# A change to a kernel

A Trainium2 kernel in raw Bass. Each change is traced through the code before it is run; then its result is given, and at the end why.

## The inputs

From the reference program:

~~~python
kernel_name = 'mk_xattn_ffn_d1_seqx_r8_7afb2b'
~~~

The reference program's inputs, by name, type and shape:

~~~text
x: float32 [4, 512, 128]
ctx_1024: float32 [4, 77, 128]
L0_xattn_Wq: float32 [128, 128]
L0_xattn_bq: float32 [128]
L0_xattn_Wk: float32 [128, 128]
L0_xattn_bk: float32 [128]
L0_xattn_Wv: float32 [128, 128]
L0_xattn_bv: float32 [128]
L0_ffn_w1: float32 [8, 512, 128]
L0_ffn_w2: float32 [8, 128, 256]
L0_ffn_router_w: float32 [8, 128]
~~~

## The kernel

This version passes the check below. Parts that the changes do not touch are left out, as marked.

~~~python
import concourse.bass as bass
from concourse import mybir
from contextlib import ExitStack
def xattn_moe_kernel(
    nc: bass.Bass,
    x_rows: bass.AP,
    x_cols: bass.AP,
    first_pack: bass.AP,
    wq_rows: bass.AP,
    later_pack: bass.AP,
    bv_row: bass.AP,
    w1_cols: bass.AP,
    w2_cols: bass.AP,
    out: bass.AP,
):
    fp32 = mybir.dt.float32
    fp32r = mybir.dt.float32r
    bf16 = mybir.dt.bfloat16
    i32 = mybir.dt.int32
    u32 = mybir.dt.uint32
    ALU = mybir.AluOpType
    ACT = mybir.ActivationFunctionType
    AX = mybir.AxisListType
    P = 128
    D = 128
    T = 512
    J = T // P
    B = x_cols.shape[1] // T
    N = B * J
    E = w1_cols.shape[1] // (4 * P)
    F = w2_cols.shape[1] // (E * D) * P
    KEYS = first_pack.shape[1] - D - 2 - E
    XW = D + E
    XV = XW + 1
    SC = KEYS + E
    EPS = 1e-5
    EARLY = 2
    MOST = E * (P - 1)
    NT_ALL = (B * 2 * T + MOST) // P
    NT_EARLY = ((EARLY + 1) * 2 * T + MOST) // P
    NSPARE = NT_ALL - B * 2 * T // P
    AFTER = [EARLY, EARLY + 1, B]
    FULL = [-(-(n * 2 * T - MOST) // P) // 2 * 2 for n in AFTER[:-1]]
    NT = [FULL[0], FULL[1] - FULL[0], NT_ALL - FULL[1]]
    G = len(NT)
    FIRST = [sum(NT[:g]) for g in range(G)]
    NPAIR = [(n + 1) // 2 for n in NT]
    PFIRST = [sum(NPAIR[:g]) for g in range(G)]
    PAIRS = sum(NPAIR)
    NTMAX = max(NT)
    W = D + 1
    CAP = B * T + P
    SPARE_ROW = E * CAP
    ROWS = SPARE_ROW + NSPARE * P
    NOWHERE = float(1 << 20)
    SEG = 2 * E
    def group_of_pair(q):
        return max(g for g in range(G) if q >= PFIRST[g])
    def tiles_of(q):
        g = group_of_pair(q)
        i = q - PFIRST[g]
        return [FIRST[g] + t for t in range(2 * i, min(2 * i + 2, NT[g]))]
    def end_of(q):
        return tiles_of(q)[-1] + 1
    def pair_of(k):
        return next(q for q in range(PAIRS) if k in tiles_of(q))
    NX = 6
    NY = 4
    NSG = 3
    NOB = 10
    W_PACK = 2
    TANH_AT = PFIRST[2] + 2
    EARLY_PAIRS = pair_of(NT_EARLY - 1) + 1
    ctx = ExitStack()
    with ctx, nc.allow_low_precision(reason="sums of whole numbers below 2**24, kept as integers"):
        def sb(name, shape, dt=fp32):
            return ctx.enter_context(nc.sbuf_tensor(name, shape, dt))
        def sem(name):
            return ctx.enter_context(nc.semaphore(name))
        fpack = sb("fpack", [D, KEYS + D + 2 + E])
        wq = sb("wq", [D, D])
        LP = (B - 1) * KEYS + D + 1 + D
# ... lines 83 to 87 left out
        at = (B - 1) * KEYS
# ... lines 89 to 92 left out
        def context(a, z):
            return fpack[:, a:z] if z <= KEYS else lpack[:, a - KEYS:z - KEYS]
# ... lines 95 to 99 left out
        ident = sb("ident", [P, P])
        centre = sb("centre", [P, P])
        ones = sb("ones", [P, P])
        ones_b = sb("ones_b", [P, P], bf16)
        before_f = sb("before_f", [P, P])
        before_b = sb("before_b", [P, P], bf16)
        half_neg = sb("half_neg", [P, J])
        zeros = sb("zeros", [P, NSPARE * W])
        iota_e = sb("iota_e", [P, E])
        iota_t = sb("iota_t", [P, NTMAX])
        iota_row = sb("iota_row", [P, NTMAX])
        under = sb("under", [P, SEG, SEG])
        weight = sb("weight", [P, SEG])
        act_warm = sb("act_warm", [P, 1])
        wq_mean = sb("wq_mean", [D, 1])
        wq_scaled = sb("wq_scaled", [D, D])
        wq_c = sb("wq_c", [D, D])
        bq_rep = sb("bq_rep", [D, P])
        bv_rep = sb("bv_rep", [D, KEYS])
# ... lines 119 to 151 left out
        left = sb("left", [P, G - 1, E])
# ... lines 153 to 160 left out
        n_seg = sb("n_seg", [P, SEG])
        r_seg = sb("r_seg", [P, SEG])
        ahead_p = sb("ahead_p", [P, G, SEG, SEG])
        ahead = sb("ahead", [P, G, SEG])
        end = sb("end", [P, G, SEG])
        off = sb("off", [P, G, SEG + 1])
        gap = sb("gap", [P, G, SEG])
        ge = sb("ge", [P, G, NTMAX, SEG])
        ge_w = sb("ge_w", [P, NTMAX, SEG])
        gap_p = sb("gap_p", [P, G, NTMAX, SEG])
        gap_s = sb("gap_s", [P, G, NTMAX])
        tab_e = sb("tab_e", [P, G * NTMAX], i32)
        tab_r = sb("tab_r", [P, G * NTMAX], i32)
        dist = sb("dist", [P, N, E])
        dist_r = sb("dist_r", [P, N, E])
        tanh_h = sb("tanh_h", [P, N, E])
        den = sb("den", [P, N, E])
        rden = sb("rden", [P, N, E])
        prob = sb("prob", [P, N, E])
# ... lines 180 to 192 left out
        part2 = sb("part2", [P, N, D])
        res = sb("res", [P, B, J, D])
        x_sorted = nc.dram_tensor("x_sorted", (ROWS, W), fp32).ap()
        y_tok = nc.dram_tensor("y_tok", (2 * N * P, D), fp32).ap()
        bank = [ctx.enter_context(nc.psum_tensor(f"bank{i}", [P, T], fp32)) for i in range(8)]
        h_ps, xT_ps, yT_ps, o_ps = bank[0:2], bank[2], bank[3], bank[4]
        k_ps, w_ps, m_ps, cb_ps = bank[0], bank[1], bank[2], bank[3]
        eT_ps, av_ps, v_ps = bank[6], bank[7], bank[7]
        def sc_of(b):
            return bank[(5, 4, 0, 5)[b]]
        def av_of(b, j):
            return av_ps[:, j * XV:(j + 1) * XV] if j < J - 1 else sc_of(b)[:, J * SC:J * SC + XV]
        def v_of(i):
            return v_ps[0:KEYS, 0:2 * XW] if i == 0 else w_ps[0:KEYS, P:P + 2 * XW]
        def pos_of(b):
            return sc_of(b)[:, 0:(J + 1) * E].rearrange("p (j e) -> p j e", e=E)
        s_fpack, s_wq, s_lpack, s_bv = sem("s_fpack"), sem("s_wq"), sem("s_lpack"), sem("s_bv")
        s_rows = [sem(f"s_rows{b}") for b in range(B)]
        s_cols = [sem(f"s_cols{b}") for b in range(B)]
        s_w1 = [sem(f"s_w1_{i}") for i in range(E // W_PACK)]
        s_w2 = sem("s_w2")
# ... lines 214 to 217 left out
        s_under0, s_under, s_pad, s_zeros, s_weight0, s_weight, s_homes = (
            sem("s_under0"), sem("s_under"), sem("s_pad"), sem("s_zeros"), sem("s_weight0"), sem("s_weight"),
            sem("s_homes"))
# ... lines 221 to 224 left out
        s_m_ps, s_m, s_cb_ps, s_cb, s_v_ps, s_v = (
            sem("s_m_ps"), sem("s_m"), sem("s_cb_ps"), sem("s_cb"), sem("s_v_ps"), sem("s_v"))
# ... lines 227 to 231 left out
        s_eT_ps, s_eT, s_av, s_x2 = sem("s_eT_ps"), sem("s_eT"), sem("s_av"), sem("s_x2")
        s_st2, s_mv2, s_veps2, s_rstd2, s_nb2, s_xn_v, s_xn_a = (
            sem("s_st2"), sem("s_mv2"), sem("s_veps2"), sem("s_rstd2"), sem("s_nb2"), sem("s_xn_v"), sem("s_xn_a"))
        s_srt, s_sel, s_pick, s_pos, s_slote, s_row0, s_slotp, s_slots = (
            sem("s_srt"), sem("s_sel"), sem("s_pick"), sem("s_pos"), sem("s_slote"), sem("s_row0"), sem("s_slotp"),
            sem("s_slots"))
        s_full, s_rest, s_fillr, s_rowtab, s_tabe, s_tabr = (
            sem("s_full"), sem("s_rest"), sem("s_fillr"), sem("s_rowtab"), sem("s_tabe"), sem("s_tabr"))
        s_scat = [sem(f"s_scat{b}") for b in range(B)]
        s_dist, s_distr, s_tanh, s_den, s_rden, s_prob, s_psum, s_rpsum, s_comb = (
            sem("s_dist"), sem("s_distr"), sem("s_tanh"), sem("s_den"), sem("s_rden"), sem("s_prob"), sem("s_psum"),
            sem("s_rpsum"), sem("s_comb"))
        s_xt = [sem(f"s_xt{i}") for i in range(NX)]
        s_xT_ps, s_xh, s_xl, s_h, s_sg, s_y = (
            sem("s_xT_ps"), sem("s_xh"), sem("s_xl"), sem("s_h"), sem("s_sg"), sem("s_y"))
        s_yT_ps, s_yT, s_o, s_ob = sem("s_yT_ps"), sem("s_yT"), sem("s_o"), sem("s_ob")
# ... lines 248 to 251 left out
        def loaded(q):
            return 16 * sum(len(tiles_of(p)) for p in range(q % NX, q + 1, NX))
        def back(q_end, i):
            return 16 * sum(len(tiles_of(q)) for q in range(q_end) if q % NOB == i)
        block = ctx.enter_context(nc.Block())
        KEY_PARTS = [(0, KEYS), (KEYS, B * KEYS)]
        def bcast(ap, n):
            return ap.unsqueeze(2).to_broadcast([ap.shape[0], ap.shape[1], n])
        def load_results(eng, b, q_end):
# ... lines 261 to 266 left out
        def _(sp):
            def load_rows(b):
                sp.dma_start(x[:, b * J:(b + 1) * J, 0:D],
                             x_rows[:, b * J * D:(b + 1) * J * D].rearrange("p (j d) -> p j d", d=D)
                             ).then_inc(s_rows[b], 16)
            def load_cols(b):
                sp.dma_start(xT[:, b, :], x_cols[:, b * T:(b + 1) * T]).then_inc(s_cols[b], 16)
            def load_w1(i):
                n = W_PACK * 2 * F
                sp.dma_start(w1_raw[:, i * W_PACK:(i + 1) * W_PACK, :].rearrange("p e f -> p (e f)"),
                             w1_cols[:, i * n:(i + 1) * n]).then_inc(s_w1[i], 16)
            def fill_spare():
                sp.wait_ge(s_zeros, 1)
                sp.dma_start(x_sorted[SPARE_ROW:ROWS, :].rearrange("(p n) d -> p (n d)", n=NSPARE), zeros[:]
                             ).then_inc(s_spare, 16)
            def fill_pads(first, n):
                sp.wait_ge(s_fillr, 1)
                for e in range(first, first + n):
                    row = sp.value_load(fill_r[0:1, e:e + 1], min_val=0, max_val=ROWS - P)
                    sp.dma_start(x_sorted[bass.ds(row, P), :], zeros[:, 0:W]).then_inc(s_pads, 16)
            def load_pair(q):
                g = group_of_pair(q)
                if q >= NX:
                    sp.wait_ge(s_xT_ps, q - NX + 1)
                    sp.wait_ge(s_home, q - NX + 1)
                for i, k in enumerate(tiles_of(q)):
                    slot = g * NTMAX + k - FIRST[g]
                    row = sp.value_load(tab_r[0:1, slot:slot + 1], min_val=0, max_val=ROWS - P)
                    sp.dma_start(xt[:, q % NX, i, :], x_sorted[bass.ds(row, P), :]).then_inc(s_xt[q % NX], 16)
            def store_out(b):
                sp.wait_ge(s_res, J * (b + 1))
                sp.dma_start(out[:, b * J * D:(b + 1) * J * D],
                             res[:, b, :, :].rearrange("p j d -> p (j d)")).then_inc(s_out, 16)
            sp.dma_start(fpack[:], first_pack).then_inc(s_fpack, 16)
            sp.dma_start(wq[:], wq_rows).then_inc(s_wq, 16)
            load_rows(0)
            load_cols(0)
            sp.dma_start(lpack[:, 0:LP], later_pack).then_inc(s_lpack, 16)
            sp.dma_start(vb[:, 0:D], bv_row.to_broadcast([KEYS, D])).then_inc(s_bv, 16)
            load_rows(1)
            load_cols(1)
# ... lines 308 to 314 left out
            load_w1(3)
            sp.dma_start(w2[:], w2_cols).then_inc(s_w2, 16)
            fill_spare()
            for g in range(G):
                if g == G - 1:
                    sp.wait_ge(s_spare, 16)
                    sp.wait_ge(s_pads, 16 * E)
                sp.wait_ge(s_tabr, g + 1)
                for b in range(AFTER[g] - (EARLY if g == 0 else 1), AFTER[g]):
                    sp.wait_ge(s_scat[b], 16 * 2 * J)
                for q in range(PFIRST[g], PFIRST[g] + NPAIR[g]):
                    load_pair(q)
                    if g == 1:
                        fill_pads(E - NPAIR[1] + q - PFIRST[1], 1)
# ... lines 329 to 332 left out
            for b in range(B):
                store_out(b)
            sp.wait_ge(s_out, 16 * B)
        @block.gpsimd
        def _(pool):
            nc.gpsimd.memset(ident[:], 0.0).then_inc(s_ident0, 1)
            nc.gpsimd.memset(half_neg[:], -0.5).then_inc(s_half, 1)
            nc.gpsimd.memset(before_f[:], 1.0).then_inc(s_before0, 1)
            pool.wait_ge(s_ident0, 1)
            nc.gpsimd.affine_select(out=ident[:], in_=ident[:], compare_op=ALU.not_equal, fill=1.0, base=0,
                                    pattern=[[-1, P]], channel_multiplier=1).then_inc(s_ident, 1)
            pool.wait_ge(s_before0, 1)
            nc.gpsimd.affine_select(out=before_f[:], in_=before_f[:], compare_op=ALU.is_gt, fill=0.0, base=0,
                                    pattern=[[1, P]], channel_multiplier=-1).then_inc(s_before1, 1)
            nc.gpsimd.memset(v[:, :, XW:XV], 1.0).then_inc(s_vones, 1)
            nc.gpsimd.memset(under[:], 1.0).then_inc(s_under0, 1)
            nc.gpsimd.memset(ones_b[:], 1.0).then_inc(s_onesb, 1)
            nc.gpsimd.memset(pick[:], 0.0).then_inc(s_pad, 1)
            nc.gpsimd.memset(zeros[:], 0.0).then_inc(s_zeros, 1)
            nc.gpsimd.memset(weight[:], 1.0).then_inc(s_weight0, 1)
            pool.wait_ge(s_under0, 1)
            nc.gpsimd.affine_select(out=under[:], in_=under[:], compare_op=ALU.is_gt, fill=0.0, base=0,
                                    pattern=[[1, SEG], [-1, SEG]], channel_multiplier=0).then_inc(s_under, 1)
            pool.wait_ge(s_weight0, 1)
            nc.gpsimd.memset(weight[:].rearrange("p (h e) -> p h e", e=E)[:, :, E - 1:E], 1.0 - E
                             ).then_inc(s_weight, 1)
            nc.gpsimd.iota(iota_e[:], pattern=[[1, E]], base=0, channel_multiplier=0,
                           allow_small_or_imprecise_dtypes=True)
            nc.gpsimd.iota(row0[:, 0, :], pattern=[[CAP, E]], base=0, channel_multiplier=0,
                           allow_small_or_imprecise_dtypes=True)
            nc.gpsimd.iota(row0_127[:], pattern=[[CAP, E]], base=1 - P, channel_multiplier=0,
                           allow_small_or_imprecise_dtypes=True)
            nc.gpsimd.iota(iota_t[:], pattern=[[1, NTMAX]], base=0, channel_multiplier=0,
                           allow_small_or_imprecise_dtypes=True)
            nc.gpsimd.iota(iota_row[:], pattern=[[P, NTMAX]], base=0, channel_multiplier=0,
                           allow_small_or_imprecise_dtypes=True).then_inc(s_iota, 1)
            nc.gpsimd.iota(xn2[:, :, :, D].rearrange("p (b j) c -> p b j c", j=J),
                           pattern=[[2 * J * P, B], [P, J], [J * P, 2]], base=-int(NOWHERE), channel_multiplier=1,
                           allow_small_or_imprecise_dtypes=True).then_inc(s_homes, 1)
            def first_norm(b):
                r = slice(b * J, (b + 1) * J)
                pool.wait_ge(s_mv, J * (b + 1))
                nc.gpsimd.tensor_scalar(veps[:, r], mv[:, r, 1], EPS, None, ALU.add).then_inc(s_veps, 1)
                pool.wait_ge(s_half, 1)
                pool.wait_ge(s_veps, b + 1)
                nc.gpsimd.tensor_tensor(rstd[:, r], veps[:, r], half_neg[:], ALU.pow).then_inc(s_rstd, 1)
            def second_norm(b):
                r = slice(b * J, (b + 1) * J)
                pool.wait_ge(s_mv2, J * (b + 1))
                nc.gpsimd.tensor_scalar(veps2[:, r], mv2[:, r, 1], EPS, None, ALU.add).then_inc(s_veps2, 1)
                pool.wait_ge(s_veps2, b + 1)
                nc.gpsimd.tensor_tensor(rstd2[:, r], veps2[:, r], half_neg[:], ALU.pow).then_inc(s_rstd2, 1)
            def scatter(b, c):
                pool.wait_ge(s_homes, 1)
                pool.wait_ge(s_slots, b + 1)
                for j in range(J):
# ... lines 389 to 393 left out
                    nc.gpsimd.indirect_dma_start(
                        out=x_sorted, out_offset=bass.IndirectOffsetOnAxis(ap=slots[:, b, i:i + 1], axis=0),
                        in_=xn2[:, b * J + j, c, :], in_offset=None,
                        bounds_check=ROWS - 1).then_inc(s_scat[b], 16)
            def send_back(q):
                pool.wait_ge(s_ob, q + 1)
# ... lines 400 to 428 left out
            def move_k(i):
                a, z = KEY_PARTS[i]
                act.wait_ge(s_k_ps, i + 1)
                nc.scalar.activation(kT[:, a:z], k_ps[:, a:z], ACT.Identity, bias=bk).then_inc(s_k, 1)
# ... lines 433 to 438 left out
            def move_cb(i):
                a, z = KEY_PARTS[i]
                act.wait_ge(s_cb_ps, i + 1)
                nc.scalar.activation(cbias[:, a:z], cb_ps[:, a:z], ACT.Copy).then_inc(s_cb, 1)
# ... lines 443 to 453 left out
            def move_eT(b):
                act.wait_ge(s_eT_ps, b + 1)
                nc.scalar.activation(eT[:, b, :], eT_ps[0:KEYS, :], ACT.Copy).then_inc(s_eT, 1)
            def round_w1(e):
                act.wait_ge(s_w1[e // W_PACK], 16)
                at = e * 4 * F
                nc.scalar.activation(w1[:, at:at + 2 * F], w1_raw[:, e, :], ACT.Copy).then_inc(s_w1hi, 1)
# ... lines 461 to 466 left out
            def router_tanh():
                act.wait_ge(s_distr, 1)
                nc.scalar.activation(tanh_h[:], dist_r[:], ACT.Tanh, scale=0.5).then_inc(s_tanh, 1)
# ... lines 470 to 539 left out
        def _(dve):
# ... lines 541 to 559 left out
            def move_wr():
                dve.wait_ge(s_wr_ps, 1)
                nc.vector.tensor_copy(m[:, :, KEYS:SC], w_ps[:, 0:E].unsqueeze(1).to_broadcast([D, B, E])
                                      ).then_inc(s_wr, 1)
            def rep_bv():
                dve.wait_ge(s_lpack, 16)
                nc.vector.tensor_scalar(bv_rep[:], ones[:, 0:KEYS], bv_col, None, ALU.mult).then_inc(s_bvrep, 1)
            def move_u():
                dve.wait_ge(s_u_ps, 2)
                nc.vector.tensor_copy(u_cols, w_ps[:, E:2 * E]).then_inc(s_u, 1)
                nc.vector.tensor_copy(vb[:, D:XW], w_ps[0:KEYS, 2 * E:3 * E]).then_inc(s_bvw, 1)
# ... lines 571 to 586 left out
            def score_max(b):
                dve.wait_ge(s_score, b + 1)
                r = slice(b * J, (b + 1) * J)
                nc.vector.tensor_reduce(nmax[:, r], attn[:, r, :], AX.X, ALU.max, negate=True).then_inc(s_nmax, 1)
            def attend(b):
                dve.wait_ge(s_av, b + 1)
                n = b * J
                sums = av_ps[:, 0:(J - 1) * XV].rearrange("p (j v) -> p j v", v=XV)[:, :, XW:XV]
                nc.vector.reciprocal(rsum[:, n:n + J - 1].unsqueeze(2), sums).then_inc(s_rsum, 1)
                nc.vector.reciprocal(rsum[:, n + J - 1:n + J], av_of(b, J - 1)[:, XW:XV]).then_inc(s_rsum, 1)
                dve.wait_ge(s_rsum, 2 * (b + 1))
                dve.wait_ge(s_xw, b + 1)
                dve.wait_ge(s_rows[b], 16)
                for j in range(J):
                    nc.vector.scalar_tensor_tensor(
                        out=x2[:, n + j, :], in0=av_of(b, j)[:, 0:XW], scalar=rsum[:, n + j:n + j + 1],
                        in1=x[:, n + j, :], op0=ALU.mult, op1=ALU.add).then_inc(s_x2, 1)
# ... lines 604 to 625 left out
            def norm_bias(b):
                r = slice(b * J, (b + 1) * J)
                dve.wait_ge(s_rstd2, b + 1)
                nc.vector.scalar_tensor_tensor(out=nbias2[:, r], in0=mv2[:, r, 0], scalar=-1.0, in1=rstd2[:, r],
                                               op0=ALU.mult, op1=ALU.mult).then_inc(s_nb2, 1)
            def normalise(b):
                dve.wait_ge(s_rstd2, b + 1)
                for n in range(b * J, (b + 1) * J):
                    nc.vector.tensor_scalar(xn2[:, n, :, 0:D], x2[:, n, 0:D].unsqueeze(1).to_broadcast([P, 2, D]), mv2[:, n, 0:1], rstd2[:, n:n + 1],
                                            ALU.subtract, ALU.mult).then_inc(s_xn_v, 1)
            def place(b):
                dve.wait_ge(s_pos, b + 1)
                dve.wait_ge(s_iota, 1)
                if b >= 1:
                    dve.wait_ge(s_row0, b)
                nc.vector.tensor_tensor(slot_e[:, b, :, :], pos_of(b)[:, 0:J, :],
                                        row0[:, b, :].unsqueeze(1).to_broadcast([P, J, E]), ALU.add).then_inc(s_slote, 1)
                nc.vector.tensor_tensor(row0[:, b + 1, :], pos_of(b)[:, J, :], row0[:, b, :], ALU.add
                                        ).then_inc(s_row0, 1)
                dve.wait_ge(s_slote, b + 1)
                nc.vector.tensor_tensor(slot_p[:, b, :, :, :], pick[:, b, :, 0:J, :],
                                        slot_e[:, b, :, :].unsqueeze(1).to_broadcast([P, 2, J, E]),
                                        ALU.mult).then_inc(s_slotp, 1)
                dve.wait_ge(s_slotp, b + 1)
                nc.vector.tensor_reduce(slots[:, b, :].rearrange("p (c j) -> p c j", c=2), slot_p[:, b, :, :, :],
                                        AX.X, ALU.add).then_inc(s_slots, 1)
            def tile_rows(g, n_of, r_of, m):
                n = NT[g]
                done = 9 * g
                dve.wait_ge(s_under, 1)
                nc.vector.tensor_tensor(ahead_p[:, g, 0:m, 0:m], n_of.unsqueeze(1).to_broadcast([P, m, m]),
                                        under[:, 0:m, 0:m], ALU.mult).then_inc(s_rowtab, 1)
                dve.wait_ge(s_rowtab, done + 1)
                nc.vector.tensor_reduce(ahead[:, g, 0:m], ahead_p[:, g, 0:m, 0:m], AX.X, ALU.add).then_inc(s_rowtab, 1)
                dve.wait_ge(s_rowtab, done + 2)
                nc.vector.tensor_tensor(end[:, g, 0:m], ahead[:, g, 0:m], n_of, ALU.add).then_inc(s_rowtab, 1)
                nc.vector.scalar_tensor_tensor(out=off[:, g, 0:m], in0=ahead[:, g, 0:m], scalar=-float(P), in1=r_of,
                                               op0=ALU.mult, op1=ALU.add).then_inc(s_rowtab, 1)
                dve.wait_ge(s_rowtab, done + 4)
                nc.vector.tensor_scalar(off[:, g, m:m + 1], end[:, g, m - 1:m], -float(P), float(SPARE_ROW), ALU.mult,
                                        ALU.add).then_inc(s_rowtab, 1)
                nc.vector.tensor_tensor(ge[:, g, 0:n, 0:m], bcast(iota_t[:, 0:n], m),
                                        end[:, g, 0:m].unsqueeze(1).to_broadcast([P, n, m]), ALU.is_ge
                                        ).then_inc(s_rowtab, 1)
                dve.wait_ge(s_rowtab, done + 5)
                nc.vector.tensor_tensor(gap[:, g, 0:m], off[:, g, 1:m + 1], off[:, g, 0:m], ALU.subtract
                                        ).then_inc(s_rowtab, 1)
                dve.wait_ge(s_rowtab, done + 7)
                nc.vector.tensor_tensor(gap_p[:, g, 0:n, 0:m], ge[:, g, 0:n, 0:m],
                                        gap[:, g, 0:m].unsqueeze(1).to_broadcast([P, n, m]), ALU.mult
                                        ).then_inc(s_rowtab, 1)
                dve.wait_ge(s_rowtab, done + 8)
                nc.vector.tensor_reduce(gap_s[:, g, 0:n], gap_p[:, g, 0:n, 0:m], AX.X, ALU.add).then_inc(s_rowtab, 1)
                dve.wait_ge(s_rowtab, done + 9)
                nc.vector.scalar_tensor_tensor(out=tab_r[:, g * NTMAX:g * NTMAX + n], in0=gap_s[:, g, 0:n],
                                               scalar=off[:, g, 0:1], in1=iota_row[:, 0:n], op0=ALU.add, op1=ALU.add
                                               ).then_inc(s_tabr, 1)
            def full_tiles(g):
                done = 4 * g
                dve.wait_ge(s_row0, AFTER[g])
                nc.vector.tensor_tensor(cnt_i[:, g, :], row0[:, AFTER[g], :], row0[:, 0, :], ALU.subtract
                                        ).then_inc(s_full, 1)
                dve.wait_ge(s_full, done + 1)
                nc.vector.tensor_scalar(full[:, g, :], cnt_i[:, g, :], 7, None, ALU.logical_shift_right
                                        ).then_inc(s_full, 1)
                dve.wait_ge(s_full, done + 2)
                n_of, r_of = full[:, 0, :], row0[:, 0, :]
                if g >= 1:
                    nc.vector.tensor_tensor(n_full[:], full[:, g, :], taken[:, g - 1, :], ALU.subtract
                                            ).then_inc(s_full, 1)
                    nc.vector.scalar_tensor_tensor(out=r_full[:], in0=taken[:, g - 1, :], scalar=float(P),
                                                   in1=row0[:, 0, :], op0=ALU.mult, op1=ALU.add).then_inc(s_full, 1)
                    done = done + 2
                    dve.wait_ge(s_full, done + 2)
                    n_of, r_of = n_full[:], r_full[:]
                tile_rows(g, n_of, r_of, E)
                n = NT[g]
                nc.vector.tensor_reduce(tab_e[:, g * NTMAX:g * NTMAX + n], ge[:, g, 0:n, 0:E], AX.X, ALU.add
                                        ).then_inc(s_tabe, 1)
                nc.vector.tensor_scalar(left[:, g, :], ahead[:, g, 0:E], -1.0, float(n), ALU.mult, ALU.add
                                        ).then_inc(s_full, 1)
                dve.wait_ge(s_full, done + 3)
                if g == 0:
                    nc.vector.scalar_tensor_tensor(out=taken[:, 0, :], in0=left[:, 0, :], scalar=0.0, in1=n_of,
                                                   op0=ALU.max, op1=ALU.min).then_inc(s_full, 1)
                    done = done - 1
                else:
                    nc.vector.tensor_scalar(cnt_up[:], cnt_i[:, g, :], float(P - 1), None, ALU.add).then_inc(s_full, 1)
                    nc.vector.scalar_tensor_tensor(out=new[:, g, :], in0=left[:, g, :], scalar=0.0, in1=n_of,
                                                   op0=ALU.max, op1=ALU.min).then_inc(s_full, 1)
                    dve.wait_ge(s_full, done + 5)
                    nc.vector.tensor_tensor(taken[:, g, :], new[:, g, :], taken[:, g - 1, :], ALU.add
                                            ).then_inc(s_full, 1)
                    done = done + 1
                dve.wait_ge(s_full, done + 5)
            def fill_rows():
                dve.wait_ge(s_row0, B)
                nc.vector.tensor_copy(fill_r[:], row0[:, B, :]).then_inc(s_fillr, 1)
            def rest_sizes():
                dve.wait_ge(s_row0, B)
                nc.vector.tensor_tensor(all_up[:], row0[:, B, :], row0_127[:], ALU.subtract).then_inc(s_rest, 1)
                nc.vector.tensor_scalar(til[:], cnt_up[:], 7, None, ALU.logical_shift_right).then_inc(s_rest, 1)
                dve.wait_ge(s_rest, 2)
                nc.vector.tensor_scalar(til_all[:], all_up[:], 7, None, ALU.logical_shift_right).then_inc(s_rest, 1)
                nc.vector.tensor_tensor(low[:], til[:], taken[:, G - 2, :], ALU.max).then_inc(s_rest, 1)
                dve.wait_ge(s_rest, 4)
                nc.vector.tensor_tensor(n_seg[:, 0:E], low[:], taken[:, G - 2, :], ALU.subtract).then_inc(s_rest, 1)
                nc.vector.tensor_tensor(n_seg[:, E:SEG], til_all[:], low[:], ALU.subtract).then_inc(s_rest, 1)
                nc.vector.scalar_tensor_tensor(out=r_seg[:, 0:E], in0=taken[:, G - 2, :], scalar=float(P),
                                               in1=row0[:, 0, :], op0=ALU.mult, op1=ALU.add).then_inc(s_rest, 1)
                nc.vector.scalar_tensor_tensor(out=r_seg[:, E:SEG], in0=low[:], scalar=float(P), in1=row0[:, 0, :],
                                               op0=ALU.mult, op1=ALU.add).then_inc(s_rest, 1)
            def rest_rows():
                dve.wait_ge(s_rest, 8)
                tile_rows(G - 1, n_seg[:], r_seg[:], SEG)
            def rest_experts():
                n = NT[G - 1]
                at = (G - 1) * NTMAX
                dve.wait_ge(s_rowtab, 9 * G)
                dve.wait_ge(s_weight, 1)
                nc.vector.tensor_tensor(ge_w[:], ge[:, G - 1, :, :], weight[:].unsqueeze(1).to_broadcast([P, n, SEG]),
                                        ALU.mult).then_inc(s_rest, 1)
                dve.wait_ge(s_rest, 9)
                nc.vector.tensor_reduce(tab_e[:, at:at + n], ge_w[:], AX.X, ALU.add).then_inc(s_tabe, 1)
            def split_w1(e):
                dve.wait_ge(s_w1[e // W_PACK], 16)
                dve.wait_ge(s_w1hi, e + 1)
                at = e * 4 * F
                nc.vector.tensor_tensor(w1[:, at + 2 * F:at + 4 * F], w1_raw[:, e, :],
                                        w1[:, at:at + 2 * F].bitcast(fp32), ALU.subtract).then_inc(s_w1lo, 1)
            def weigh_a():
                dve.wait_ge(s_srt, N)
                dve.wait_ge(s_rstd2, B)
                nc.vector.tensor_tensor(dist[:], srt[:], srt[:, :, 0:1].to_broadcast([P, N, E]), ALU.subtract
                                        ).then_inc(s_dist, 1)
                dve.wait_ge(s_dist, 1)
                nc.vector.tensor_tensor(dist_r[:], dist[:], bcast(rstd2[:], E), ALU.mult).then_inc(s_distr, 1)
            def weigh_b():
                dve.wait_ge(s_tanh, 1)
                nc.vector.tensor_scalar(den[:], tanh_h[:], -1.0, 1.0, ALU.mult, ALU.add).then_inc(s_den, 1)
                dve.wait_ge(s_den, 1)
                nc.vector.reciprocal(rden[:], den[:]).then_inc(s_rden, 1)
                dve.wait_ge(s_rden, 1)
                nc.vector.scalar_tensor_tensor(out=prob[:], in0=tanh_h[:], scalar=1.0, in1=rden[:], op0=ALU.add,
                                               op1=ALU.mult).then_inc(s_prob, 1)
                dve.wait_ge(s_prob, 1)
                nc.vector.tensor_reduce(psum_e[:], prob[:], AX.X, ALU.add).then_inc(s_psum, 1)
                dve.wait_ge(s_psum, 1)
                nc.vector.reciprocal(rpsum[:], psum_e[:]).then_inc(s_rpsum, 1)
                dve.wait_ge(s_rpsum, 1)
                nc.vector.tensor_tensor(comb[:], prob[:, :, 0:2], bcast(rpsum[:], 2), ALU.mult).then_inc(s_comb, 1)
            def add_first(b):
                dve.wait_ge(s_ga[b], 16)
# ... lines 779 to 797 left out
            def split_x(q):
                dve.wait_ge(s_xh, q + 1)
                if q >= 2:
                    dve.wait_ge(s_h, end_of(q - 2))
                n = len(tiles_of(q))
                nc.vector.tensor_tensor(xlT[:, q % 2, 0:n, :], xT_ps[:, 0:n * P].rearrange("p (n t) -> p n t", n=n),
                                        xhT[:, q % 2, 0:n, :].bitcast(fp32), ALU.subtract).then_inc(s_xl, 1)
# ... lines 805 to 817 left out
            def find_homes(q):
                t = tiles_of(q)
                n = len(t)
                dve.wait_ge(s_xt[q % NX], loaded(q))
                nc.vector.tensor_scalar(home[:, t[0]:t[0] + n], xt[:, q % NX, 0:n, D], NOWHERE, None, ALU.add
                                        ).then_inc(s_home, 1)
# ... lines 824 to 853 left out
            select(2)
            scores(3)
            score_max(3)
            place(2)
            full_tiles(0)
            split_w1(2)
            norm_bias(2)
            split_w1(3)
            attend(3)
            second_stats(3)
            select(3)
            split_w1(4)
            split_w1(5)
            place(3)
            fill_rows()
            split_w1(6)
            split_w1(7)
            norm_bias(3)
            full_tiles(1)
            split_x(0)
            find_homes(0)
            for q in range(PAIRS + 2):
                if q < PAIRS:
                    for k in tiles_of(q):
                        multiply(k)
                if q + 1 < PAIRS:
                    split_x(q + 1)
                    find_homes(q + 1)
                if q >= 2:
                    move_o(q - 2)
                if q == 0:
                    rest_sizes()
                if q == 1:
                    rest_rows()
                if q == 2:
                    rest_experts()
                if q == TANH_AT - 1:
                    weigh_a()
                if q == TANH_AT + 1:
                    weigh_b()
            combine(0)
            for b in range(1, B):
                combine_scaled(b)
        @block.tensor
        def _(pe):
            def project_keys(i):
                a, z = KEY_PARTS[i]
                if i >= 1:
                    pe.wait_ge(s_k, i)
                nc.tensor.matmul(k_ps[:, a:z], wkT, context(a, z), start=True, stop=True).then_inc(s_k_ps, 1)
            def fold_query(i):
                a, z = KEY_PARTS[i]
                pe.wait_ge(s_k, i + 1)
                if i >= 1:
                    pe.wait_ge(s_m, i)
                nc.tensor.matmul(m_ps[:, a:z], wq_c[:], kT[:, a:z], start=True, stop=True).then_inc(s_m_ps, 1)
                pe.wait_ge(s_bqrep, 1)
                if i >= 1:
                    pe.wait_ge(s_cb, i)
                nc.tensor.matmul(cb_ps[:, a:z], bq_rep[:], kT[:, a:z], start=True, stop=True).then_inc(s_cb_ps, 1)
            def centre_router():
                pe.wait_ge(s_centre, 1)
                nc.tensor.matmul(w_ps[:, 0:E], centre[:], wrT, start=True, stop=True).then_inc(s_wr_ps, 1)
            def route_values():
                pe.wait_ge(s_wr, 1)
                nc.tensor.matmul(w_ps[:, E:2 * E], wv_rows, wr_c, start=True, stop=True).then_inc(s_u_ps, 1)
                pe.wait_ge(s_bvrep, 1)
                nc.tensor.matmul(w_ps[0:KEYS, 2 * E:3 * E], bv_rep[:], wr_c, start=True, stop=True).then_inc(s_u_ps, 1)
# ... lines 922 to 942 left out
            def transpose_attn(b):
                if b >= 1:
                    pe.wait_ge(s_eT, b)
                for j in range(J):
                    pe.wait_ge(s_exp, b * J + j + 1)
                    last = nc.tensor.transpose(eT_ps[0:KEYS, j * P:(j + 1) * P], attn[:, b * J + j, :], ident[:])
                last.then_inc(s_eT_ps, 1)
            def weigh_values(b):
                pe.wait_ge(s_v, b // 2 + 1)
                pe.wait_ge(s_vones, 1)
                pe.wait_ge(s_eT, b + 1)
                pe.wait_ge(s_xw, b + 1)
                if b >= 1:
                    pe.wait_ge(s_x2, J * b)
                for j in range(J):
                    last = nc.tensor.matmul(av_of(b, j), eT[:, b, j * P:(j + 1) * P], v[:, b, :], start=True, stop=True)
                last.then_inc(s_av, 1)
            def count(b):
                pos = pos_of(b)
                pe.wait_ge(s_pick, b + 1)
                pe.wait_ge(s_before, 1)
                pe.wait_ge(s_onesb, 1)
                for c in range(2):
                    nc.tensor.matmul(pos, before_b[:], pick[:, b, c, :, :], start=c == 0, stop=False)
                for j in range(J):
                    for c in range(2):
                        last = nc.tensor.matmul(pos[:, j + 1:J + 1, :], ones_b[:],
                                                pick[:, b, c, j:j + 1, :].to_broadcast([P, J - j, E]), start=False,
                                                stop=j == J - 1 and c == 1)
                last.then_inc(s_pos, 1)
# ... lines 973 to 979 left out
            def expand(q, k, expert):
# ... lines 981 to 990 left out
                pe.wait_ge(s_xl, q + 1)
                nc.tensor.matmul(o, low, w_high, start=False, stop=True).then_inc(s_h, 1)
            def transpose_y(q):
                if q >= 1:
                    pe.wait_ge(s_yT, q)
                for i, k in enumerate(tiles_of(q)):
                    pe.wait_ge(s_y, k + 1)
                    for c in range(2):
                        at = i * F + c * P
                        last = nc.tensor.transpose(yT_ps[:, at:at + P], y[:, k % NY, c * P:(c + 1) * P], ident[:])
                last.then_inc(s_yT_ps, 1)
            def contract(q, experts):
                pe.wait_ge(s_yT, q + 1)
                if q >= 1:
                    pe.wait_ge(s_ob, q)
                for i, k in enumerate(tiles_of(q)):
                    for c in range(2):
                        last = nc.tensor.matmul(o_ps[:, i * D:(i + 1) * D], yT[:, q % 2, i, c * P:(c + 1) * P],
                                                w2[:, bass.ds(experts[k] * (2 * D) + c * D, D)],
                                                start=c == 0, stop=c == 1)
                last.then_inc(s_o, 1)
            pe.wait_ge(s_fpack, 16)
            project_keys(0)
            centre_router()
            pe.wait_ge(s_wqc, 1)
            fold_query(0)
            score(0)
            pe.wait_ge(s_lpack, 16)
# ... lines 1019 to 1030 left out
            count(0)
            transpose_attn(2)
            score(3)
            count(1)
            weigh_values(2)
            count(2)
            transpose_attn(3)
            weigh_values(3)
            count(3)
            experts = {}
            def load_experts(q):
                g = group_of_pair(q)
                pe.wait_ge(s_tabe, g + 1)
                for k in tiles_of(q):
                    slot = g * NTMAX + k - FIRST[g]
                    experts[k] = pe.value_load(tab_e[0:1, slot:slot + 1], min_val=0, max_val=E - 1)
            load_experts(0)
            pe.wait_ge(s_slote, B)
            pe.wait_ge(s_row0, B)
            pe.wait_ge(s_x2, B * J)
            pe.wait_ge(s_w1lo, E)
            pe.wait_ge(s_w2, 16)
# ... lines 1053 to 1058 left out
                if q + 1 < PAIRS:
                    transpose_rows(q + 1)
                if 1 <= q <= PAIRS:
                    transpose_y(q - 1)
                if q >= 2:
                    contract(q - 2, experts)
def kernel(**inputs):
    import numpy as np
    import concourse.bacc as bacc
    from concourse.bass_utils import run_bass_kernel_spmd
    x = np.asarray(inputs["x"])
    context = np.asarray(inputs["ctx_1024"])
    B, T, D = x.shape
    w1 = np.asarray(inputs["L0_ffn_w1"])
    w2 = np.asarray(inputs["L0_ffn_w2"])
    E = w1.shape[0]
    P = 128
    wv = np.asarray(inputs["L0_xattn_Wv"])
    bv = np.asarray(inputs["L0_xattn_bv"])
    tokens = x.reshape(B * T, D)
    arrays = {
        "x_rows": tokens.reshape(B * T // P, P, D).transpose(1, 0, 2).reshape(P, -1),
        "x_cols": tokens.T,
        "first_pack": np.concatenate([context[0].T, np.asarray(inputs["L0_xattn_Wk"]).T,
                                      np.asarray(inputs["L0_xattn_bk"])[:, None],
                                      np.asarray(inputs["L0_xattn_bq"])[:, None],
                                      np.asarray(inputs["L0_ffn_router_w"]).T], axis=1),
        "wq_rows": np.asarray(inputs["L0_xattn_Wq"]),
        "later_pack": np.concatenate([context[1:].reshape(-1, D).T, wv, bv[:, None], wv.T], axis=1),
        "bv_row": bv[None, :],
        "w1_cols": w1.transpose(2, 0, 1).reshape(D, -1),
        "w2_cols": w2.reshape(E, D, 2, P).transpose(3, 0, 2, 1).reshape(P, -1),
    }
    arrays = {name: np.ascontiguousarray(a) for name, a in arrays.items()}
    nc = bacc.Bacc("TRN2", target_bir_lowering=False, num_devices=1)
    args = {name: nc.dram_tensor(name, a.shape, mybir.dt.from_np(a.dtype), kind="ExternalInput").ap()
            for name, a in arrays.items()}
    out = nc.dram_tensor("out", (P, B * T // P * D), mybir.dt.float32, kind="ExternalOutput").ap()
    xattn_moe_kernel(nc, out=out, **args)
    r = run_bass_kernel_spmd(nc, [arrays], core_ids=[0])
    tokens_out = r.results[0]["out"].reshape(P, B * T // P, D).transpose(1, 0, 2)
    return np.ascontiguousarray(tokens_out).reshape(B, T, D)
~~~

## The check

Each version is built for the chip and then run in the instruction-level simulator with its race detector on. The run must end, and the outputs must be finite and agree with the reference within bounds. A version can fail by a data race, a semaphore race, a deadlock, NaN or inf, wrong values, a read of memory that it has not written, or a refusal by the build. The simulator fills memory that was never written with NaN and refuses most reads of bytes that still belong to an earlier tile.

## Change 1, to the kernel above

~~~diff
--- before.py
+++ after.py
@@ -69,6 +69,7 @@
     NSG = 3
     NOB = 10
     W_PACK = 2
+    TABLES_AT = 2
     TANH_AT = PFIRST[2] + 2
     EARLY_PAIRS = pair_of(NT_EARLY - 1) + 1
     ctx = ExitStack()
@@ -106,10 +107,10 @@
         half_neg = sb("half_neg", [P, J])
         zeros = sb("zeros", [P, NSPARE * W])
         iota_e = sb("iota_e", [P, E])
-        iota_t = sb("iota_t", [P, NTMAX])
-        iota_row = sb("iota_row", [P, NTMAX])
+        tile_no = sb("tile_no", [P, 1])
+        tile_row = sb("tile_row", [P, 1])
         under = sb("under", [P, SEG, SEG])
-        weight = sb("weight", [P, SEG])
+        jumps = sb("jumps", [P, G, 2, SEG])
         act_warm = sb("act_warm", [P, 1])
         wq_mean = sb("wq_mean", [D, 1])
         wq_scaled = sb("wq_scaled", [D, D])
@@ -164,13 +165,10 @@
         ahead = sb("ahead", [P, G, SEG])
         end = sb("end", [P, G, SEG])
         off = sb("off", [P, G, SEG + 1])
-        gap = sb("gap", [P, G, SEG])
-        ge = sb("ge", [P, G, NTMAX, SEG])
-        ge_w = sb("ge_w", [P, NTMAX, SEG])
-        gap_p = sb("gap_p", [P, G, NTMAX, SEG])
-        gap_s = sb("gap_s", [P, G, NTMAX])
-        tab_e = sb("tab_e", [P, G * NTMAX], i32)
-        tab_r = sb("tab_r", [P, G * NTMAX], i32)
+        behind = sb("behind", [P, G, 2, SEG])
+        sums = sb("sums", [P, G, 2])
+        row_col = sb("row_col", [P, G])
+        tab = sb("tab", [1, G, 2, NTMAX], i32)
         dist = sb("dist", [P, N, E])
         dist_r = sb("dist_r", [P, N, E])
         tanh_h = sb("tanh_h", [P, N, E])
@@ -204,6 +202,8 @@
             return av_ps[:, j * XV:(j + 1) * XV] if j < J - 1 else sc_of(b)[:, J * SC:J * SC + XV]
         def v_of(i):
             return v_ps[0:KEYS, 0:2 * XW] if i == 0 else w_ps[0:KEYS, P:P + 2 * XW]
+        def tab_of(g):
+            return (yT_ps if g == 0 else eT_ps)[0:1, 0:2 * NT[g]]
         def pos_of(b):
             return sc_of(b)[:, 0:(J + 1) * E].rearrange("p (j e) -> p j e", e=E)
         s_fpack, s_wq, s_lpack, s_bv = sem("s_fpack"), sem("s_wq"), sem("s_lpack"), sem("s_bv")
@@ -235,8 +235,8 @@
         s_srt, s_sel, s_pick, s_pos, s_slote, s_row0, s_slotp, s_slots = (
             sem("s_srt"), sem("s_sel"), sem("s_pick"), sem("s_pos"), sem("s_slote"), sem("s_row0"), sem("s_slotp"),
             sem("s_slots"))
-        s_full, s_rest, s_fillr, s_rowtab, s_tabe, s_tabr = (
-            sem("s_full"), sem("s_rest"), sem("s_fillr"), sem("s_rowtab"), sem("s_tabe"), sem("s_tabr"))
+        s_full, s_rest, s_fillr, s_rowtab, s_tab_ps, s_tab = (
+            sem("s_full"), sem("s_rest"), sem("s_fillr"), sem("s_rowtab"), sem("s_tab_ps"), sem("s_tab"))
         s_scat = [sem(f"s_scat{b}") for b in range(B)]
         s_dist, s_distr, s_tanh, s_den, s_rden, s_prob, s_psum, s_rpsum, s_comb = (
             sem("s_dist"), sem("s_distr"), sem("s_tanh"), sem("s_den"), sem("s_rden"), sem("s_prob"), sem("s_psum"),
@@ -290,8 +290,8 @@
                     sp.wait_ge(s_xT_ps, q - NX + 1)
                     sp.wait_ge(s_home, q - NX + 1)
                 for i, k in enumerate(tiles_of(q)):
-                    slot = g * NTMAX + k - FIRST[g]
-                    row = sp.value_load(tab_r[0:1, slot:slot + 1], min_val=0, max_val=ROWS - P)
+                    slot = k - FIRST[g]
+                    row = sp.value_load(tab[0:1, g, 0, slot:slot + 1], min_val=0, max_val=ROWS - P)
                     sp.dma_start(xt[:, q % NX, i, :], x_sorted[bass.ds(row, P), :]).then_inc(s_xt[q % NX], 16)
             def store_out(b):
                 sp.wait_ge(s_res, J * (b + 1))
@@ -319,7 +319,7 @@
                 if g == G - 1:
                     sp.wait_ge(s_spare, 16)
                     sp.wait_ge(s_pads, 16 * E)
-                sp.wait_ge(s_tabr, g + 1)
+                sp.wait_ge(s_tab, g + 1)
                 for b in range(AFTER[g] - (EARLY if g == 0 else 1), AFTER[g]):
                     sp.wait_ge(s_scat[b], 16 * 2 * J)
                 for q in range(PFIRST[g], PFIRST[g] + NPAIR[g]):
@@ -349,12 +349,12 @@
             nc.gpsimd.memset(ones_b[:], 1.0).then_inc(s_onesb, 1)
             nc.gpsimd.memset(pick[:], 0.0).then_inc(s_pad, 1)
             nc.gpsimd.memset(zeros[:], 0.0).then_inc(s_zeros, 1)
-            nc.gpsimd.memset(weight[:], 1.0).then_inc(s_weight0, 1)
+            nc.gpsimd.memset(jumps[:], 1.0).then_inc(s_weight0, 1)
             pool.wait_ge(s_under0, 1)
             nc.gpsimd.affine_select(out=under[:], in_=under[:], compare_op=ALU.is_gt, fill=0.0, base=0,
                                     pattern=[[1, SEG], [-1, SEG]], channel_multiplier=0).then_inc(s_under, 1)
             pool.wait_ge(s_weight0, 1)
-            nc.gpsimd.memset(weight[:].rearrange("p (h e) -> p h e", e=E)[:, :, E - 1:E], 1.0 - E
+            nc.gpsimd.memset(jumps[:, G - 1, 1, :].rearrange("p (h e) -> p h e", e=E)[:, :, E - 1:E], 1.0 - E
                              ).then_inc(s_weight, 1)
             nc.gpsimd.iota(iota_e[:], pattern=[[1, E]], base=0, channel_multiplier=0,
                            allow_small_or_imprecise_dtypes=True)
@@ -362,9 +362,9 @@
                            allow_small_or_imprecise_dtypes=True)
             nc.gpsimd.iota(row0_127[:], pattern=[[CAP, E]], base=1 - P, channel_multiplier=0,
                            allow_small_or_imprecise_dtypes=True)
-            nc.gpsimd.iota(iota_t[:], pattern=[[1, NTMAX]], base=0, channel_multiplier=0,
+            nc.gpsimd.iota(tile_no[:], pattern=[[0, 1]], base=0, channel_multiplier=1,
                            allow_small_or_imprecise_dtypes=True)
-            nc.gpsimd.iota(iota_row[:], pattern=[[P, NTMAX]], base=0, channel_multiplier=0,
+            nc.gpsimd.iota(tile_row[:], pattern=[[0, 1]], base=0, channel_multiplier=P,
                            allow_small_or_imprecise_dtypes=True).then_inc(s_iota, 1)
             nc.gpsimd.iota(xn2[:, :, :, D].rearrange("p (b j) c -> p b j c", j=J),
                            pattern=[[2 * J * P, B], [P, J], [J * P, 2]], base=-int(NOWHERE), channel_multiplier=1,
@@ -650,7 +650,6 @@
                 nc.vector.tensor_reduce(slots[:, b, :].rearrange("p (c j) -> p c j", c=2), slot_p[:, b, :, :, :],
                                         AX.X, ALU.add).then_inc(s_slots, 1)
             def tile_rows(g, n_of, r_of, m):
-                n = NT[g]
                 done = 9 * g
                 dve.wait_ge(s_under, 1)
                 nc.vector.tensor_tensor(ahead_p[:, g, 0:m, 0:m], n_of.unsqueeze(1).to_broadcast([P, m, m]),
@@ -664,22 +663,25 @@
                 dve.wait_ge(s_rowtab, done + 4)
                 nc.vector.tensor_scalar(off[:, g, m:m + 1], end[:, g, m - 1:m], -float(P), float(SPARE_ROW), ALU.mult,
                                         ALU.add).then_inc(s_rowtab, 1)
-                nc.vector.tensor_tensor(ge[:, g, 0:n, 0:m], bcast(iota_t[:, 0:n], m),
-                                        end[:, g, 0:m].unsqueeze(1).to_broadcast([P, n, m]), ALU.is_ge
+                dve.wait_ge(s_rowtab, done + 5)
+                dve.wait_ge(s_weight, 1)
+                nc.vector.tensor_tensor(jumps[:, g, 0, 0:m], off[:, g, 1:m + 1], off[:, g, 0:m], ALU.subtract
                                         ).then_inc(s_rowtab, 1)
-                dve.wait_ge(s_rowtab, done + 5)
-                nc.vector.tensor_tensor(gap[:, g, 0:m], off[:, g, 1:m + 1], off[:, g, 0:m], ALU.subtract
-                                        ).then_inc(s_rowtab, 1)
+                dve.wait_ge(s_rowtab, done + 6)
+                nc.vector.scalar_tensor_tensor(out=behind[:, g, :, 0:m],
+                                               in0=end[:, g, 0:m].unsqueeze(1).to_broadcast([P, 2, m]),
+                                               scalar=tile_no[:], in1=jumps[:, g, :, 0:m], op0=ALU.is_le,
+                                               op1=ALU.mult).then_inc(s_rowtab, 1)
                 dve.wait_ge(s_rowtab, done + 7)
-                nc.vector.tensor_tensor(gap_p[:, g, 0:n, 0:m], ge[:, g, 0:n, 0:m],
-                                        gap[:, g, 0:m].unsqueeze(1).to_broadcast([P, n, m]), ALU.mult
-                                        ).then_inc(s_rowtab, 1)
+                nc.vector.tensor_reduce(sums[:, g, :], behind[:, g, :, 0:m], AX.X, ALU.add).then_inc(s_rowtab, 1)
                 dve.wait_ge(s_rowtab, done + 8)
-                nc.vector.tensor_reduce(gap_s[:, g, 0:n], gap_p[:, g, 0:n, 0:m], AX.X, ALU.add).then_inc(s_rowtab, 1)
-                dve.wait_ge(s_rowtab, done + 9)
-                nc.vector.scalar_tensor_tensor(out=tab_r[:, g * NTMAX:g * NTMAX + n], in0=gap_s[:, g, 0:n],
-                                               scalar=off[:, g, 0:1], in1=iota_row[:, 0:n], op0=ALU.add, op1=ALU.add
-                                               ).then_inc(s_tabr, 1)
+                nc.vector.scalar_tensor_tensor(out=row_col[:, g:g + 1], in0=sums[:, g, 0:1], scalar=off[:, g, 0:1],
+                                               in1=tile_row[:], op0=ALU.add, op1=ALU.add).then_inc(s_rowtab, 1)
+            def move_tables(g):
+                n = NT[g]
+                dve.wait_ge(s_tab_ps, g + 1)
+                nc.vector.tensor_copy(tab[:, g, :, 0:n], tab_of(g).rearrange("p (c n) -> p c n", c=2)
+                                      ).then_inc(s_tab, 1)
             def full_tiles(g):
                 done = 4 * g
                 dve.wait_ge(s_row0, AFTER[g])
@@ -699,10 +701,7 @@
                     dve.wait_ge(s_full, done + 2)
                     n_of, r_of = n_full[:], r_full[:]
                 tile_rows(g, n_of, r_of, E)
-                n = NT[g]
-                nc.vector.tensor_reduce(tab_e[:, g * NTMAX:g * NTMAX + n], ge[:, g, 0:n, 0:E], AX.X, ALU.add
-                                        ).then_inc(s_tabe, 1)
-                nc.vector.tensor_scalar(left[:, g, :], ahead[:, g, 0:E], -1.0, float(n), ALU.mult, ALU.add
+                nc.vector.tensor_scalar(left[:, g, :], ahead[:, g, 0:E], -1.0, float(NT[g]), ALU.mult, ALU.add
                                         ).then_inc(s_full, 1)
                 dve.wait_ge(s_full, done + 3)
                 if g == 0:
@@ -738,15 +737,6 @@
             def rest_rows():
                 dve.wait_ge(s_rest, 8)
                 tile_rows(G - 1, n_seg[:], r_seg[:], SEG)
-            def rest_experts():
-                n = NT[G - 1]
-                at = (G - 1) * NTMAX
-                dve.wait_ge(s_rowtab, 9 * G)
-                dve.wait_ge(s_weight, 1)
-                nc.vector.tensor_tensor(ge_w[:], ge[:, G - 1, :, :], weight[:].unsqueeze(1).to_broadcast([P, n, SEG]),
-                                        ALU.mult).then_inc(s_rest, 1)
-                dve.wait_ge(s_rest, 9)
-                nc.vector.tensor_reduce(tab_e[:, at:at + n], ge_w[:], AX.X, ALU.add).then_inc(s_tabe, 1)
             def split_w1(e):
                 dve.wait_ge(s_w1[e // W_PACK], 16)
                 dve.wait_ge(s_w1hi, e + 1)
@@ -857,6 +847,7 @@
             place(2)
             full_tiles(0)
             split_w1(2)
+            move_tables(0)
             norm_bias(2)
             split_w1(3)
             attend(3)
@@ -872,6 +863,7 @@
             full_tiles(1)
             split_x(0)
             find_homes(0)
+            move_tables(1)
             for q in range(PAIRS + 2):
                 if q < PAIRS:
                     for k in tiles_of(q):
@@ -885,8 +877,8 @@
                     rest_sizes()
                 if q == 1:
                     rest_rows()
-                if q == 2:
-                    rest_experts()
+                if q == TABLES_AT + 1:
+                    move_tables(G - 1)
                 if q == TANH_AT - 1:
                     weigh_a()
                 if q == TANH_AT + 1:
@@ -1009,6 +1001,16 @@
                                                 w2[:, bass.ds(experts[k] * (2 * D) + c * D, D)],
                                                 start=c == 0, stop=c == 1)
                 last.then_inc(s_o, 1)
+            def transpose_tables(g):
+                n = NT[g]
+                pe.wait_ge(s_rowtab, 9 * (g + 1))
+                if g == 0:
+                    pe.wait_ge(s_cb, 2)
+                else:
+                    pe.wait_ge(s_eT, B)
+                    pe.wait_ge(s_tab, g)
+                nc.tensor.transpose(tab_of(g)[:, 0:n], row_col[0:n, g:g + 1], ident[0:n, 0:n])
+                nc.tensor.transpose(tab_of(g)[:, n:2 * n], sums[0:n, g, 1:2], ident[0:n, 0:n]).then_inc(s_tab_ps, 1)
             pe.wait_ge(s_fpack, 16)
             project_keys(0)
             centre_router()
@@ -1034,16 +1036,18 @@
             count(1)
             weigh_values(2)
             count(2)
+            transpose_tables(0)
             transpose_attn(3)
             weigh_values(3)
             count(3)
+            transpose_tables(1)
             experts = {}
             def load_experts(q):
                 g = group_of_pair(q)
-                pe.wait_ge(s_tabe, g + 1)
+                pe.wait_ge(s_tab, g + 1)
                 for k in tiles_of(q):
-                    slot = g * NTMAX + k - FIRST[g]
-                    experts[k] = pe.value_load(tab_e[0:1, slot:slot + 1], min_val=0, max_val=E - 1)
+                    slot = k - FIRST[g]
+                    experts[k] = pe.value_load(tab[0:1, g, 1, slot:slot + 1], min_val=0, max_val=E - 1)
             load_experts(0)
             pe.wait_ge(s_slote, B)
             pe.wait_ge(s_row0, B)
@@ -1062,6 +1066,8 @@
                     transpose_y(q - 1)
                 if q >= 2:
                     contract(q - 2, experts)
+                if q == TABLES_AT:
+                    transpose_tables(G - 1)
 def kernel(**inputs):
     import numpy as np
     import concourse.bacc as bacc
~~~

### Trace

1. The hunks in order.
   - `TABLES_AT = 2` is new.
   - SBUF: `iota_t`, `iota_row`, `weight`, `gap`, `ge`, `ge_w`, `gap_p`, `gap_s`, `tab_e`, `tab_r` go. `tile_no`, `tile_row`, `jumps`, `behind`, `sums`, `row_col`, `tab` come.
   - `tab_of(g)`: bank 3 for g=0, bank 6 for g=1,2.
   - Semaphores: `s_tabe`, `s_tabr` become `s_tab_ps`, `s_tab`.
   - SP: `load_pair` and the group wait use `tab`, `s_tab`.
   - Pool: memsets of `jumps`, iotas of `tile_no`, `tile_row`.
   - DVE: `tile_rows` rewritten, `move_tables` added, `rest_experts` and a `tab_e` reduce removed, calls placed.
   - PE: `transpose_tables` added with three calls; `load_experts` reads `tab`.

2. Sizes. `sc_of` has four entries, so B=4; `split_w1(7)` is the last, so E=8 and SEG=16. NT_ALL = (4096+1016)//128 = 39. FULL = [8, 16], from ceil(1032/128)=9 and ceil(2056/128)=17 rounded down to even. So NT = [8, 8, 23], NPAIR = [4, 4, 12], PFIRST = [0, 4, 8], PAIRS = 20, NTMAX = 23. A tile number now lives on a partition, and 23 fits in 128. SBUF use shrinks: `ge` and `gap_p` alone were 3·23·16 words each.

3. Pool side. `memset(jumps[:], 1.0)` increments `s_weight0`; Pool waits for it and then overwrites `jumps[:, 2, 1, :]` at e=7 of both halves with -7, raising `s_weight`. DVE takes `dve.wait_ge(s_weight, 1)` before writing `jumps[:, g, 0, 0:m]`, so neither memset can land on top of it. `tile_no` has no increment; does `s_iota` cover it? The GPSIMD page of the Trainium skill says completion joins all eight cores, while each core takes its own share of instructions in turn. Each core writes its partitions of `tile_no` before those of `tile_row`, so completion of the latter covers the former. `place` waits `s_iota` before `full_tiles(0)`.

4. Count of `s_rowtab` inside `tile_rows`: `ahead_p` 1, `ahead` 2, `end` 3, `off` 4, `off[m]` 5, `jumps` 6, `behind` 7, `sums` 8, `row_col` 9. Nine per group still agrees with `done = 9 * g`. Readers: `off[m]` after +4, `jumps` after +5, `behind` after +6, the reduce after +7, `row_col` after +8. The final +9 wait is gone; can the next group's wait for 10 be met early? Only DVE increments this semaphore, and 10 needs both `row_col` and the next `ahead_p`. For g=2 the wait is 19, with 18 earlier increments. No threshold can be reached without its producer.

5. Arithmetic. Old: sum over segments of (t >= end)·gap, plus `off[0]`, plus 128·t. New on partition t: `in0=end`, `scalar=tile_no[:]`, `op0=ALU.is_le` gives end <= t, the same predicate; it is multiplied by `jumps`. Plane 0 gives the row and plane 1 the expert: ones for g=0,1, weights for g=2. Both weight positions 7 and 15 carry -7, as before. `tile_row` is 128·p. Shapes are [P,2,m] for all three tensors and [P,2] for the reduce.

6. Does each partition hold the same `end` and `off`? Formerly only partition 0 mattered. `row0[:, 0, :]`, `row0_127` and `under` use `channel_multiplier=0`. `row0[:, b+1]` adds `pos_of(b)[:, J, :]`. There `before_b` multiplies pick column J, zeroed by the memset of `pick` (the writes by `select` are left out), and `ones_b` adds the full column sum on every partition. Values are therefore replicated, and partition 22 holds the same `end` and `off` as partition 0.

7. Transpose operands. `row_col[0:n, g:g+1]` is [n,1], `ident[0:n, 0:n]` is [n,n], output [1,n] in fp32. For n=23 the output is 92 bytes, and both halves take 184 bytes of a 2048-byte bank. The second transpose may clear bits of the first, but the PSUM page says bits are cleared and data kept, and nothing accumulates. Row numbers stay below 17408 + 7·128 = 18304, exact in fp32. Start partitions are all 0. `tab` is [1, 3, 2, 23] int32 on one partition; the DVE copy has [1,2,n] on both sides and reads PSUM legally.

8. Bank 3, group 0. Earlier content is `cb_ps`, read by ACT in `move_cb`; PE does `wait_ge(s_cb, 2)`, matching two KEY_PARTS. DVE reads after `s_tab_ps` 1. The next PE writer is `transpose_y(0)`, behind `load_experts(0)` with `pe.wait_ge(s_tab, 1)`. The three accesses are chained, so no collision on that bank.

9. Bank 6, groups 1 and 2. `wait_ge(s_eT, B)` means all four ACT reads of `eT_ps` are finished. For g=2, `wait_ge(s_tab, 2)` means the group 1 copy has completed. `transpose_attn(3)` precedes `transpose_tables(1)` on PE. Printed users of bank 6 end there.

10. Start-up deadlock? PE stops in `transpose_tables(0)` for `s_rowtab` 9. DVE reaches `full_tiles(0)` after `place(2)`, which needs `s_pos` 3 from `count(2)`, earlier on PE. Then DVE stops in `move_tables(0)`, which PE can now meet. `attend(3)` follows and needs `weigh_values(3)`, which PE reaches without any later DVE result. That queue order has no cycle.

11. Group 1: PE after `count(3)` waits for `s_rowtab` 18. DVE before it runs `attend(3)`, `select(3)`, `place(3)`, the splits, `norm_bias(3)` and `full_tiles(1)`. `s_pos` 4 and `s_av` 4 are already issued; the splits were needed by PE anyway through `s_w1lo`. `norm_bias(3)` needs Pool's `second_norm(3)`, fed by `second_stats(3)`; the Pool call order is left out. Then DVE does `split_x(0)` before `move_tables(1)`. `split_x(0)` needs rows of pair 0, which SP loads on `s_tab` 1, not 2. The PE side needs only `s_tab` 1 in `load_experts(0)`. Hence `move_tables(1)` is reached, and SP goes on to pairs 4 to 7 at `s_tab` 2.

12. Group 2: DVE raises 27 in `rest_rows` at its q=1. PE waits for it at the end of q=2, and its work by then needs DVE through pair 2 rows, `split_x(2)` included, which precedes `rest_rows`. DVE copies at q=3, after `multiply` of pair 3 and `split_x(4)`. Pair 3's expansion comes after PE's q=2; pair 4 was loaded on `s_tab` 2. First use of group 2 is pair 8, with five pairs of slack. The place of later `load_experts` calls is left out.

13. Removed waits. `rest_experts` took increment 9 of `s_rest`; the only remaining wait there is 8, fed by eight operations in `rest_sizes`. `left` reads `ahead`, covered by the +2 wait and all later ones. `s_full` counts are untouched, since the removed reduce used `s_tabe`. SP and PE each read `tab` after `s_tab` g+1, with index planes 0 and 1 matching row and expert; groups use separate slots, so copying group 2 cannot disturb loads of group 1.

14. Weighing: no fault follows from the printed lines. The riskiest new access is the table transpose into bank 3, closed by `pe.wait_ge(s_cb, 2)` before it and `pe.wait_ge(s_tab, g + 1)` before `transpose_y(0)`. The residue is the unprinted Pool order and the later calls of `load_experts`. The forecast is that the version passes.

Verdict before the run: it passes the check (chance of passing: 88 in 100).

### Result

The version passed the check. It also gave the right result on a Trainium2 chip.

## Why change 1 passed

A near version failed with a data race:

~~~text
PsumBankConflict: PSUM bank conflict (core 0): DVE READ(bank4) and the earlier PE WRITE(bank4) both use PSUM bank 4, partitions 0-31, and nothing orders them: the earlier instruction is PE instruction #145 and engine DVE is only synchronized with PE instructions through #143.
Prior Instruction I-2757 :  PE Matmult out=[dt.float32@bank4_set+489:[[512, 1], [1, 23]]] in=[dt.float32@ident_set:[[128, 23], [1, 23]], dt.float32@sums_set+5:[[6, 23], [1, 1]]] start_tensor_calc=True stop_tensor_calc=True is_transpose=True tile_size=(32, 32) tile_position=(0, 0)  update:S[s_tab_ps]++1
[cut]
~~~

From that version to this one:

~~~diff
--- before.py
+++ after.py
@@ -195,5 +195,4 @@
         bank = [ctx.enter_context(nc.psum_tensor(f"bank{i}", [P, T], fp32)) for i in range(8)]
         h_ps, xT_ps, yT_ps, o_ps = bank[0:2], bank[2], bank[3], bank[4]
-        tab_ps = bank[4][0:1, T - 2 * NTMAX:T]
         k_ps, w_ps, m_ps, cb_ps = bank[0], bank[1], bank[2], bank[3]
         eT_ps, av_ps, v_ps = bank[6], bank[7], bank[7]
@@ -204,4 +203,6 @@
         def v_of(i):
             return v_ps[0:KEYS, 0:2 * XW] if i == 0 else w_ps[0:KEYS, P:P + 2 * XW]
+        def tab_of(g):
+            return (yT_ps if g == 0 else eT_ps)[0:1, 0:2 * NT[g]]
         def pos_of(b):
             return sc_of(b)[:, 0:(J + 1) * E].rearrange("p (j e) -> p j e", e=E)
@@ -680,5 +681,5 @@
                 n = NT[g]
                 dve.wait_ge(s_tab_ps, g + 1)
-                nc.vector.tensor_copy(tab[:, g, :, 0:n], tab_ps[:, 0:2 * n].rearrange("p (c n) -> p c n", c=2)
+                nc.vector.tensor_copy(tab[:, g, :, 0:n], tab_of(g).rearrange("p (c n) -> p c n", c=2)
                                       ).then_inc(s_tab, 1)
             def full_tiles(g):
@@ -1004,8 +1005,11 @@
                 n = NT[g]
                 pe.wait_ge(s_rowtab, 9 * (g + 1))
-                if g >= 1:
+                if g == 0:
+                    pe.wait_ge(s_cb, 2)
+                else:
+                    pe.wait_ge(s_eT, B)
                     pe.wait_ge(s_tab, g)
-                nc.tensor.transpose(tab_ps[:, 0:n], row_col[0:n, g:g + 1], ident[0:n, 0:n])
-                nc.tensor.transpose(tab_ps[:, n:2 * n], sums[0:n, g, 1:2], ident[0:n, 0:n]).then_inc(s_tab_ps, 1)
+                nc.tensor.transpose(tab_of(g)[:, 0:n], row_col[0:n, g:g + 1], ident[0:n, 0:n])
+                nc.tensor.transpose(tab_of(g)[:, n:2 * n], sums[0:n, g, 1:2], ident[0:n, 0:n]).then_inc(s_tab_ps, 1)
             pe.wait_ge(s_fpack, 16)
             project_keys(0)
~~~

The easiest place to break is the third table transpose, issued on PE inside the pair loop at `q == TABLES_AT`, just after `contract(0)`. Bank 4 is then in use as `o_ps`: `contract` writes it, and DVE's `move_o`, whose body is left out, likely reads it.

The near version put every table in `bank[4][0:1, T - 2 * NTMAX:T]`. Its message names a PE transpose of 23 columns at `sums_set+5`, which is g=2, plane 1, written at column 512 - 46 + 23 = 489. A DVE read of bank 4 was ordered only through PE #143, while the transpose is #145. The DVE instruction is cut. Likely it is `move_o(0)`, released by `s_o` from the last `contract` matmul before the two transposes.

Disjoint columns do not help. The Trainium skill's PSUM page says two engines collide on one bank and quadrant whatever the address, and the message applies that rule.

Here `tab_of` gives g=2 `eT_ps`, bank 6. `pe.wait_ge(s_eT, B)` finishes its ACT reads, `pe.wait_ge(s_tab, g)` finishes the group 1 copy, and no printed loop access uses that bank. Group 0 takes bank 3, behind `pe.wait_ge(s_cb, 2)` and ahead of `transpose_y(0)`, which follows the `s_tab` wait in `load_experts(0)`.

The trace in hindsight. The forecast was right. Steps 8 and 9 decided it: bank 3 and bank 6 each have every earlier reader finished before the table transpose. Recounted: NT 8, 8, 23; 20 pairs; `s_rowtab` 9, 18, 27; eight increments of `s_rest`; 184 bytes of table in bank 6 for group 2, and 64 bytes in bank 3 for group 0.

One statement is false: step 13 calls 8 the only remaining wait on `s_rest`, but `rest_sizes` also waits for 2 and 4, both fed by its own earlier increments, so the conclusion stands. Step 14 ranked bank 3 as riskiest, while the near run points at group 2 inside the loop, which step 9 had closed. Steps 6, 11 and 12 rested in part on left-out lines: the writes by `select`, the Pool order and the later `load_experts` calls. The pass settles those doubts about deadlock and values, and the chip result was also right.

To carry over. When a small PE result borrows part of a PSUM bank, list every other engine's access to that whole bank at each point of issue, loop iterations included. Separate columns do not separate engines; a semaphore chain or another bank does.
